# A change to a kernel

A Trainium2 kernel in raw Bass. Each change is traced through the code before it is run; then its result is given, and at the end why.

## The inputs

From the reference program:

~~~python
kernel_name = 'mk_gps_d2_gnn_r16_a80ff8'
~~~

The reference program's inputs, by name, type and shape:

~~~text
x: float32 [6250, 256]
src: int32 [100000]
dst: int32 [100000]
edge_weight: float32 [100000]
L0_gnn_w1: float32 [256, 256]
L0_gnn_gamma1: float32 [256]
L0_gnn_beta1: float32 [256]
L0_gnn_w2: float32 [256, 256]
L0_gnn_eps_weight: float32 [1]
L0_gnn_gamma_h: float32 [256]
L0_gnn_beta_h: float32 [256]
L0_mix_wq: float32 [256, 256]
L0_mix_bq: float32 [256]
L0_mix_wk: float32 [256, 256]
L0_mix_bk: float32 [256]
L0_mix_wv: float32 [256, 256]
L0_mix_bv: float32 [256]
L0_mix_wo: float32 [256, 256]
L0_mix_bo: float32 [256]
L0_ffn_router_w: float32 [32, 256]
L0_ffn_router_b: float32 [32]
L0_ffn_W1: float32 [32, 256, 64]
L0_ffn_b1: float32 [32, 64]
L0_ffn_W2: float32 [32, 64, 256]
L0_ffn_b2: float32 [32, 256]
L1_gnn_W1: float32 [256, 256]
L1_gnn_b1: float32 [256]
L1_gnn_W2: float32 [256, 256]
L1_gnn_b2: float32 [256]
L1_mix_W_qk: float32 [2, 256, 256]
L1_mix_b_qk: float32 [2, 256]
L1_mix_W_v: float32 [256, 256]
L1_mix_b_v: float32 [256]
L1_mix_gamma: float32 [256]
L1_mix_beta: float32 [256]
L1_ffn_W_fx: float32 [256, 512]
L1_ffn_b_fx: float32 [512]
L1_ffn_W_x: float32 [256, 512]
L1_ffn_b_x: float32 [512]
L1_ffn_W_slice: float32 [64, 64]
L1_ffn_b_slice: float32 [64]
L1_ffn_W_q: float32 [64, 64]
L1_ffn_W_k: float32 [64, 64]
L1_ffn_W_v: float32 [64, 64]
L1_ffn_W_out: float32 [512, 256]
L1_ffn_b_out: float32 [256]
L1_ffn_temperature: float32 [1, 8, 1, 1]
~~~

## The kernel

This version passes the check below. Parts that the changes do not touch are left out, as marked.

~~~python
from contextlib import ExitStack
import concourse.bass as bass
from concourse import mybir
F32 = mybir.dt.float32
I32 = mybir.dt.int32
BF16 = mybir.dt.bfloat16
ALU = mybir.AluOpType
ACT = mybir.ActivationFunctionType
AX = mybir.AxisListType
N, E, D = 6250, 100000, 256
P = 128
C = D // P
# ... lines 13 to 21 left out
WIN = 128
# ... lines 23 to 26 left out
HEADS, EXPERTS, HID = 8, 32, 64
# ... lines 28 to 81 left out
def pe_turn(kit, eng, bank, src, tiles, done):
    for j, w in enumerate(tiles):
        for c in range(C):
            ins = eng.transpose(bank[:, c * BODY + j * P:c * BODY + j * P + w],
                                src[0:w, j, c * P:(c + 1) * P], kit.ident[0:w, 0:w])
# ... lines 87 to 157 left out
def stage_setup(nc, kit, a, d):
    k = kit
    with Stage(nc, kit) as st:
# ... lines 161 to 175 left out
        with nc.Block() as block:
# ... lines 177 to 212 left out
            def _(pool):
# ... lines 214 to 218 left out
                pool.memset(k.ident[:], 0.0).then_inc(idn, 1)
# ... lines 220 to 226 left out
                pool.affine_select(out=k.ident[:], in_=k.ident[:], compare_op=ALU.not_equal, fill=1.0, base=0,
# ... lines 228 to 238 left out
                pool.iota(k.iota_i[:], [[1, P]], base=0, channel_multiplier=0).then_inc(idn, 1)
# ... lines 240 to 249 left out
            def _(dve):
# ... lines 251 to 256 left out
                then(dve.tensor_copy(k.iota[:], k.iota_i[:]))
# ... lines 258 to 264 left out
                then(dve.tensor_scalar(okc[0:NG, 2:3], okc[0:NG, 1:2], float(WIN - 1), None, ALU.is_le))
# ... lines 266 to 294 left out
            def _(pe):
# ... lines 296 to 304 left out
                for x in (esrc, edst, rel, eew):
                    for u in range(0, GT, 4):
                        b = go()
                        for q in range(4):
                            ins = pe.transpose(b[:, q * NG:(q + 1) * NG], x[0:NG, (u + q) * P:(u + q + 1) * P], k.ident[0:NG, 0:NG])
                        ins.then_inc(tdone, 1)
                b = go()
                pe.transpose(b[0:1, 0:NG], okc[0:NG, 0:1], k.ident[0:NG, 0:NG]).then_inc(tdone, 1)
# ... lines 313 to 315 left out
                for x in (raw["L0_gnn_w1"], raw["L0_gnn_w2"]):
                    for c in range(C):
                        b = go()
                        for o in range(C):
                            ins = pe.transpose(b[:, o * P:(o + 1) * P], x[:, o, c * P:(c + 1) * P], k.ident[:])
                        ins.then_inc(tdone, 1)
                for c in range(C):
                    b = go()
                    pe.transpose(b[:, 0:EXPERTS], rraw[:, c * P:(c + 1) * P], k.ident[0:EXPERTS, 0:EXPERTS]).then_inc(tdone, 1)
# ... lines 325 to 375 left out
class LinearAttention:
# ... lines 377 to 419 left out
    def engine(self, sp=None, act=None, dve=None, pe=None):
# ... lines 421 to 518 left out
    def turn_A(self):
# ... lines 520 to 523 left out
        for c in range(C):
            for bank, o in ((2, 0), (5, 1)):
                pe.transpose(k.bank[bank][:, c * P:(c + 1) * P], self.A[:, c, o * P:(o + 1) * P], k.ident[:])
            ins = pe.transpose(k.bank[6][0:1, c * P:(c + 1) * P], self.A[:, c, D:D + 1], k.ident[:])
# ... lines 528 to 531 left out
        for bank, o in ((2, 0), (5, 1)):
# ... lines 533 to 639 left out
    def turn_back(self, v, _):
# ... lines 641 to 645 left out
        for j, w in enumerate(self.tiles(v)):
            for c in range(C):
                ins = pe.transpose(k.bank[6][0:w, j * D + c * P:j * D + (c + 1) * P], self.s[:, c, j * P:j * P + w], k.ident[:])
# ... lines 649 to 661 left out
class Between:
# ... lines 663 to 702 left out
    def engine(self, sp=None, act=None, dve=None, pe=None):
# ... lines 704 to 710 left out
        sp, j, u, before = self.e_sp, n % self.XN, n % self.KEYS, n - self.XN
# ... lines 712 to 784 left out
    def spread(self):
        pe, k = self.e_pe, self.k
        pe.wait_ge(self.mb_done, 1)
        for c in range(C):
            ins = pe.matmul(k.bank[4][:, c * P:(c + 1) * P], self.mb[:, c, :], k.ident[:], start=True, stop=True)
# ... lines 790 to 867 left out
    def turn_t(self, i, w):
        pe, k = self.e_pe, self.k
        wait(pe, self.t_done, i + 1)
        for c in range(C):
            ins = pe.transpose(k.bank[6][:, c * P:c * P + w], self.t[i % self.T][0:w, c * P:(c + 1) * P], k.ident[0:w, 0:w])
# ... lines 873 to 888 left out
    def turn_A(self):
# ... lines 890 to 892 left out
        for c in range(C):
            for o in range(C):
                ins = pe.transpose(k.bank[2 + o][:, c * P:(c + 1) * P], self.A[:, c, o * P:(o + 1) * P], k.ident[:])
# ... lines 896 to 945 left out
class Slices:
# ... lines 947 to 972 left out
    def engine(self, sp=None, act=None, dve=None, pe=None):
# ... lines 974 to 1008 left out
    def turn2(self, i, w):
# ... lines 1010 to 1013 left out
        for c in range(C):
            ins = pe.transpose(k.bank[2][:, c * P:c * P + w], self.xn[i % self.XN][0:w, c * P:(c + 1) * P], k.ident[0:w, 0:w])
# ... lines 1016 to 1021 left out
    def mix(self, i, w):
# ... lines 1023 to 1027 left out
        for c in range(C):
            ins = pe.matmul(k.bank[2][0:w, c * P:(c + 1) * P], self.h[i % 2][:, c, 0:w], k.ident[:], start=False, stop=(c == C - 1))
# ... lines 1030 to 1040 left out
        ins.then_inc(self.stat_done, 1)
        wait(dve, self.stat_done, i + 1)
        wait(dve, self.xn3_done, i)
        dve.bn_aggr(self.mv[0:w, :], self.stat[0:w, :, :].rearrange("p c s -> p (c s)")).then_inc(self.mv_done, 1)
    def root(self, i, w):
        act, k = self.e_act, self.k
        wait(act, self.mv_done, i + 1)
        wait(act, self.rs_done, i)
        act.activation(self.sd[0:w, :], self.mv[0:w, 1:2], ACT.Sqrt, bias=k.eps[0:w, :]).then_inc(self.sd_done, 1)
    def normalise(self, i, w):
        dve, x3, xn3 = self.e_dve, self.x3(i, w), self.xn3[i % self.LG]
        wait(dve, self.sd_done, i + 1)
        wait(dve, self.xn3_done, i)
        dve.reciprocal(self.rs[0:w, :], self.sd[0:w, :]).then_inc(self.rs_done, 1)
        wait(dve, self.rs_done, i + 1)
        wait(dve, self.summed, i - self.LG + 1)
        dve.tensor_scalar(xn3[0:w, :].rearrange("p (c n) -> p c n", c=C), x3, self.mv[0:w, 0:1], self.rs[0:w, :], ALU.subtract, ALU.mult).then_inc(self.xn3_done, 1)
    def turn3(self, i, w):
        pe, k = self.e_pe, self.k
        wait(pe, self.xn3_done, i + 1)
        for c in range(C):
            ins = pe.transpose(k.bank[2][:, c * P:c * P + w], self.xn3[i % self.LG][0:w, c * P:(c + 1) * P], k.ident[0:w, 0:w])
        ins.then_inc(self.turned3, 1)
    def copy_xnT3(self, i, w):
        act = self.e_act
        wait(act, self.turned3, i + 1)
        wait(act, self.lg_psum, i - 1)
        act.activation(self.xnT3[i % 2][:, :, 0:w], chunks(self.k.bank[2])[:, :, 0:w], ACT.Copy).then_inc(self.xnT3_done, 1)
    def logits(self, i, w):
        pe, k = self.e_pe, self.k
        wait(pe, self.xnT3_done, i + 1)
        wait(pe, self.lg_done, i)
        wait(pe, self.swT_done, i - 1)
        for c in range(C):
            ins = pe.matmul(k.bank[6][0:w, :], self.xnT3[i % 2][:, c, 0:w], k.wxs[:, c, :], start=(c == 0), stop=(c == C - 1))
        ins.then_inc(self.lg_psum, 1)
    def below_max(self, i, w):
        dve, k, lg, mx = self.e_dve, self.k, self.lg[i % self.LG], self.mx[i % 2]
        wait(dve, self.lg_psum, i + 1)
        wait(dve, self.summed, i - self.LG + 1)
        wait(dve, self.sw_turned, i - self.LG + 1)
        dve.tensor_tensor(lg[0:w, :], k.bank[6][0:w, :], k.bxs[0:w, :], ALU.add).then_inc(self.lg_done, 1)
        wait(dve, self.lg_done, i + 1)
        dve.tensor_reduce(mx[0:w, :], self.heads(lg, w), AX.X, ALU.max).then_inc(self.mx_done, 1)
        wait(dve, self.mx_done, i + 1)
        dve.tensor_tensor(self.heads(lg, w), self.heads(lg, w), self.over(mx, w), ALU.subtract).then_inc(self.sub_done, 1)
    def exp(self, i, w):
        act, lg = self.e_act, self.lg[i % self.LG]
        wait(act, self.sub_done, i + 1)
        act.activation(lg[0:w, :], lg[0:w, :], ACT.Exp).then_inc(self.e_done, 1)
    def weights(self, i, w):
        dve, lg = self.e_dve, self.lg[i % self.LG]
        wait(dve, self.e_done, i + 1)
        wait(dve, self.sw_done, i)
        dve.tensor_reduce(self.tot[0:w, :], self.heads(lg, w), AX.X, ALU.add).then_inc(self.tot_done, 1)
        wait(dve, self.tot_done, 2 * i + 1)
        dve.reciprocal(self.tot[0:w, :], self.tot[0:w, :]).then_inc(self.tot_done, 1)
        wait(dve, self.tot_done, 2 * i + 2)
        dve.tensor_tensor(self.heads(lg, w), self.heads(lg, w), self.over(self.tot, w), ALU.mult).then_inc(self.sw_done, 1)
    def sums(self, i, w):
        pe, k, lg = self.e_pe, self.k, self.lg[i % self.LG]
        wait(pe, self.sw_done, i + 1)
        last = i == NTILE - 1
        for q in range(HEADS * SLICES // P):
            sw = lg[0:w, q * P:(q + 1) * P]
            ins = pe.matmul(k.bank[3 + q // 2][:, q % 2 * D:(q % 2 + 1) * D], sw, self.xn3[i % self.LG][0:w, :], start=(i == 0 and q % 2 == 0), stop=last and q % 2 == 1)
        ins.then_inc(self.summed, 1)
    def turn_sw(self, i, w):
        pe, k, lg = self.e_pe, self.k, self.lg[i % self.LG]
        wait(pe, self.sw_done, i + 1)
        wait(pe, self.lg_done, min(i + 2, NTILE))
        for q in range(HEADS * SLICES // P):
            ins = pe.transpose(k.bank[6][:, q * P:q * P + w], lg[0:w, q * P:(q + 1) * P], k.ident[0:w, 0:w])
        ins.then_inc(self.sw_turned, 1)
    def copy_swT(self, i, w):
        act = self.e_act
        wait(act, self.sw_turned, i + 1)
        wait(act, self.stored[i % 2], 16 * (i // 2))
        for q in range(HEADS * SLICES // P):
            ins = act.activation(self.swT[i % 2][:, q, 0:w], self.k.bank[6][:, q * P:q * P + w], ACT.Copy, accum_out=self.k.norms[:, q, i:i + 1])
# ... lines 1121 to 1127 stand in the diff
        side = side_of(st, a, d)
        g = [st.sb(f"g{r}", [P, GT, GW]) for r in range(RING)]
        m = [st.sb(f"m{r}", [P, GT, P]) for r in range(ONEHOTS)]
        eq = [st.sb(f"eq{r}", [P, GT, P], BF16) for r in range(ONEHOTS)] if count else []
        s = [st.sb(f"s{h}", [P, SW]) for h in range(2)]
        drow = st.sb("drow", [P, P], I32)
        ndup = st.sb("ndup", [P, 1])
        sidx = st.sb("sidx", [P, 1], I32)
        gathered = [[st.pool_dma(f"gathered{r}_{h}") for h in range(2)] for r in range(RING)]
        m_done, multiplied, copied, window_turned, acc_added, ones_set = (
            st.sem(n) for n in ("m_done", "multiplied", "copied", "window_turned", "acc_added", "ones_set"))
        blank, cleared, row_loaded, dup_done, idx_done, weighted, row_done, scattered, at_loaded, at_turned = (
            st.sem(n) for n in ("blank", "cleared", "row_loaded", "dup_done", "idx_done", "weighted", "row_done", "scattered", "at_loaded", "at_turned"))
        gsp, gact, gpool, fetched = st.sem("gsp"), st.sem("gact"), st.sem("gpool"), st.pool_dma("fetched")
        NB = NG // 2
        ROUNDS = max(NB + 1, NTILE + side.longest)
        def at_step(steps, name, i):
            for fn, lag in steps.get(name, ()):
                if 0 <= i - lag < NTILE:
                    fn(i - lag, width(i - lag))
        def main_sp(sp):
            for i in range(NTILE):
                side.move(i, width(i))
        def main_pool(pool):
            for n in range(NG):
                for u in range(GT):
                    if u % 4 == 0:
                        wait(pool, multiplied, 2 * (n - RING) + u // 4 + 1)
                    t = n * GT + u
                    pool.indirect_dma_start(g[n % RING][:, u, 0:D], None, table, bass.IndirectOffsetOnAxis(ap=k.src_i[:, t:t + 1], axis=0)).then_inc(gathered[n % RING][u // 4], 16)
        def main_act(act):
            def copy(n):
                wait(act, multiplied, 2 * (n + 1))
                wait(act, window_turned, n - 1)
                act.activation(s[n % 2][:], k.bank[n % 2][:, 0:SW], ACT.Copy).then_inc(copied, 1)
            for i in range(ROUNDS):
                for slot in range(2 * GT):
                    if slot == 1 and 0 < i <= NB:
                        copy(2 * i - 1)
                    if slot == 9 and i < NB:
                        copy(2 * i)
                    at_step(side.act, slot, i)
        def main_dve(dve):
            def prepare(n):
                if n >= NG:
                    return
                r = n % ONEHOTS
                wait(dve, multiplied, 2 * (n - ONEHOTS + 1))
                for u in range(GT):
                    t = n * GT + u
                    if count:
                        dve.tensor_scalar(eq[r][:, u, :], k.iota[:], k.rel_f[:, t:t + 1], None, ALU.is_equal)
                    ins = dve.tensor_scalar(m[r][:, u, :], k.iota[:], k.rel_f[:, t:t + 1], k.ew_f[:, t:t + 1], ALU.is_equal, ALU.mult)
                ins.then_inc(m_done, 1)
            def finish(n):
                base = dve.value_load(k.base_i[0:1, n:n + 1], min_val=0, max_val=N)
                wait(dve, window_turned, n + 1)
                wait(dve, acc_added, n)
                if count:
                    to = k.dinv[0:2, bass.ds(base, WIN)]
                    dve.tensor_tensor(to, k.bank[7][0:2, D:D + WIN], to, ALU.add)
                at = k.accT[:, :, bass.ds(base, WIN)]
                dve.tensor_tensor(at, chunks(k.bank[7]), at, ALU.add).then_inc(acc_added, 1)
            if count:
                for r in range(RING):
                    ins = dve.memset(g[r][:, :, D:D + 1], 1.0)
                ins.then_inc(ones_set, 1)
            prepare(0)
            prepare(1)
            for i in range(ROUNDS):
                for h in range(2):
                    at_step(side.dve, (h, "a"), i)
                    prepare(2 * i + h + 2)
                    if 0 < 2 * i + h <= NG:
                        finish(2 * i + h - 1)
                        if side.follows and h == 0:
                            wait(dve, acc_added, 2 * i)
                    at_step(side.dve, (h, "b"), i)
        def main_pe(pe):
            def turn_window(n):
                wait(pe, copied, n + 1)
                wait(pe, acc_added, n)
                if count:
                    pe.transpose(k.bank[7][0:2, D:D + WIN], s[n % 2][:, D:SW], k.ident[:])
                for c in range(C):
                    ins = pe.transpose(k.bank[7][:, c * P:(c + 1) * P], s[n % 2][:, c * P:(c + 1) * P], k.ident[:])
                ins.then_inc(window_turned, 1)
            def tile(n, u):
                r, o, b = n % RING, n % ONEHOTS, k.bank[n % 2]
                if u == 0:
                    wait(pe, m_done, n + 1)
# ... lines 1219 to 1224 stand in the diff
                if count:
                    ins = pe.matmul(b[:, GW:SW], eq[o][:, u, :], k.ones_b[:, 0:1], start=False, stop=(u == GT - 1))
                if u % 4 == 3:
                    ins.then_inc(multiplied, 1)
            for i in range(ROUNDS):
                for slot in range(2 * GT):
                    n = 2 * i + slot // GT
                    if n < NG:
                        tile(n, slot % GT)
                    if slot % GT == 3 and 0 < n <= NG:
                        turn_window(n - 1)
                    at_step(side.pe, slot, i)
        def tiles_of_edges(eng, body):
            body(0)
            with eng.Fori(1, NET) as t:
                body(t)
        def tiles_of_nodes(eng, body):
            body(0)
            with eng.Fori(1, NTILE - 1) as t:
                body(t)
            body(NTILE - 1)
        gx = g[0][:, 0, 0:D]
        flat = lambda t: t[:].rearrange("p u d -> p (u d)")[:, 0:AW]
        gw, r = flat(g[1]), flat(g[2])
        ma, mb = m[0][:, 0, :], m[1][:, 0, :]
        gidx = st.sb("gidx", [P, 1], I32)
        def general_sp(sp):
            sp.wait_ge(blank, 1)
            for n in range(NTILE):
                sp.dma_start(d.acc[n * P:(n + 1) * P, :], r).then_inc(cleared, 16)
            def body(t):
                wait(sp, m_done, t, gsp)
                wait(sp, dup_done, 2 * t, gsp)
                sp.dma_start(drow[:], bass.AP(tensor=d.dst.tensor, offset=t * P, ap=[[0, P], [1, P]])).then_inc(row_loaded, 16)
            tiles_of_edges(sp, body)
            sp.wait_ge(scattered, 16 * NET)
            def back(t):
                wait(sp, acc_added, t, gsp)
                sp.dma_start(gw, tile_rows(d.acc, t, P)).then_inc(at_loaded, 16)
            tiles_of_nodes(sp, back)
        def general_pool(pool):
            pool.wait_ge(cleared, 16 * NTILE)
            def body(t):
                wait(pool, idx_done, t + 1, gpool)
                wait(pool, weighted, t, gpool)
                pool.indirect_dma_start(gx, None, table, bass.IndirectOffsetOnAxis(ap=gidx[:], axis=0)).then_inc(fetched, 16)
                wait(pool, row_done, t + 1, gpool)
                wait(pool, scattered, 16 * t, gpool)
                pool.indirect_dma_start(d.acc, bass.IndirectOffsetOnAxis(ap=sidx[:], axis=0), r, None,
                                        bounds_check=N - 1, oob_is_err=False, compute_op=ALU.add).then_inc(scattered, 16)
            tiles_of_edges(pool, body)
            pool.wait_ge(scattered, 16 * NET)
        def general_act(act):
            def body(t):
                wait(act, multiplied, t, gact)
                wait(act, fetched, 16 * (t + 1), gact)
                act.activation(gw[:, 0:D], gx, ACT.Copy, scale=k.ew_f[:, bass.ds(t, 1)])
                act.activation(gw[:, D:D + 1], k.ew_f[:, bass.ds(t, 1)], ACT.Copy)
                act.activation(gw[:, D + 1:AW], k.ones[:, 0:1], ACT.Copy).then_inc(weighted, 1)
            tiles_of_edges(act, body)
        def general_dve(dve):
            dve.memset(r, 0.0).then_inc(blank, 1)
            dve.wait_ge(cleared, 16 * NTILE)
            def body(t):
                wait(dve, weighted, t)
                dve.tensor_copy(gidx[:], k.src_i[:, bass.ds(t, 1)]).then_inc(idx_done, 1)
                wait(dve, multiplied, t)
                wait(dve, row_loaded, 16 * (t + 1))
                dve.tensor_scalar(ma, drow[:], k.dst_f[:, bass.ds(t, 1)], None, ALU.is_equal).then_inc(m_done, 1)
                wait(dve, dup_done, 2 * t)
                wait(dve, m_done, t + 1)
                dve.tensor_tensor(mb, ma, k.tri[:], ALU.mult).then_inc(dup_done, 1)
                wait(dve, dup_done, 2 * t + 1)
                wait(dve, row_done, t)
                dve.tensor_reduce(ndup[:], mb, AX.X, ALU.add).then_inc(dup_done, 1)
                wait(dve, dup_done, 2 * t + 2)
                wait(dve, scattered, 16 * t)
                dve.scalar_tensor_tensor(out=sidx[:], in0=ndup[:], scalar=FAR, in1=k.dst_f[:, bass.ds(t, 1)], op0=ALU.mult, op1=ALU.add)
                wait(dve, multiplied, t + 1)
                dve.tensor_copy(r, k.bank[0][:, 0:AW]).then_inc(row_done, 1)
            tiles_of_edges(dve, body)
            def back(t):
                w = width(t)
                wait(dve, at_turned, t + 1)
                wait(dve, acc_added, t)
                if count:
                    dve.tensor_copy(k.dinv[0:2, bass.ds(t * P, w)], k.bank[1][0:2, D:D + w])
# ... lines 1312 to 1318 left out
        def general_pe(pe):
# ... lines 1320 to 1325 left out
            def back(t):
                wait(pe, at_loaded, 16 * (t + 1))
                wait(pe, acc_added, t)
                if count:
                    pe.transpose(k.bank[1][0:2, D:D + P], gw[:, D:AW], k.ident[:])
                for c in range(C):
                    ins = pe.transpose(k.bank[1][:, c * P:(c + 1) * P], gw[:, c * P:(c + 1) * P], k.ident[:])
# ... lines 1333 to 1397 left out
def stage_gnn_first(nc, kit, a, d):
    k = kit
    with Stage(nc, kit) as st:
# ... lines 1401 to 1415 left out
        with nc.Block() as block:
# ... lines 1417 to 1454 left out
            def _(pe):
                for i in range(NBLK):
# ... lines 1457 to 1463 left out
                    if 0 <= h < HEADS:
                        wait(pe, wfirst, 16 * 6)
                        wait(pe, wxT_done, h)
                        for c in range(C):
                            ins = pe.transpose(k.bank[4][0:SDIM, c * P:(c + 1) * P], wx[:, c, h * SDIM:(h + 1) * SDIM], k.ident[:])
# ... lines 1469 to 1477 left out
                for c in range(C):
                    for o in range(C):
                        ins = pe.transpose(k.bank[7][:, c * D + o * P:c * D + (o + 1) * P], raw_q[:, o, c * P:(c + 1) * P], k.ident[:])
                ins.then_inc(q_turned, 1)
                wait(pe, raised, 6)
                pe.transpose(k.bank[6][:, 0:NTILE], degt[:, 0, :], k.ident[0:NTILE, 0:NTILE]).then_inc(wd_psum, 1)
# ... lines 1484 to 1622 left out
def stage_route(nc, kit, a, d):
    k = kit
    LASTT = NTILE - 1
    with Stage(nc, kit) as st:
# ... lines 1627 to 1633 left out
        with Stage(nc, kit) as sr:
# ... lines 1635 to 1644 left out
            count = sr.sb("count", [P, EXPERTS])
# ... lines 1646 to 1667 left out
            with nc.Block() as block:
# ... lines 1669 to 1709 left out
                def _(dve):
# ... lines 1711 to 1723 left out
                    then(dve.memset(count[:], 0.0))
# ... lines 1725 to 1736 left out
                    def choose(u):
# ... lines 1738 to 1745 left out
                        then(dve.scalar_tensor_tensor(out=eq[0:w, at, :], in0=eq[0:w, at, :], scalar=-64.0, in1=over_tiles(k.iota[0:w, 0:EXPERTS], w, m), op0=ALU.mult, op1=ALU.add))
                        then(dve.tensor_reduce(first[0:w, at], eq[0:w, at, :], AX.X, ALU.min))
                        dve.tensor_tensor(one[0:w, at, :], eq[0:w, at, :], over_experts(first[0:w, at], w, m), ALU.is_equal).then_inc(one_done, 1)
                    def place(u):
# ... lines 1750 to 1756 left out
                        then(dve.tensor_tensor(eq[0:w, at, :], bank[0:w, 0:m * EXPERTS].rearrange("p (t e) -> p t e", e=EXPERTS), over_tiles(count[0:w, :], w, m), ALU.add))
                        then(dve.tensor_tensor(eq[0:w, at, :], eq[0:w, at, :], one[0:w, at, :], ALU.mult))
                        dve.tensor_tensor(count[:], count[:], bank[:, 4 * EXPERTS:5 * EXPERTS], ALU.add).then_inc(counted, 1)
# ... lines 1760 to 1764 left out
                    dve.scalar_tensor_tensor(out=k.tail_row[:], in0=k.iota[0:1, 0:EXPERTS], scalar=float(REGION * P), in1=count[0:1, :], op0=ALU.mult, op1=ALU.add).then_inc(tails_known, 1)
                    then(dve.tensor_scalar(pages_i[:], count[:], float(P - 1), None, ALU.add))
# ... lines 1767 to 1785 left out
                def _(pe):
                    def turn_back(u):
                        wait(pe, r_done, u.n + 1)
                        wait(pe, x1_done, u.n - 1)
                        for j, w in enumerate(u.tiles):
                            for c in range(C):
                                ins = pe.transpose(k.bank[6 + u.n % 2][0:w, j * D + c * P:j * D + (c + 1) * P], rT[u][:, c, j * P:j * P + w], k.ident[:])
# ... lines 1793 to 1824 left out
                    pe.transpose(k.bank[0][0:1, P:P + SORTED], tab[0:SORTED, 0:1], k.ident[0:SORTED, 0:SORTED])
                    pe.transpose(k.bank[0][0:1, 2 * P:2 * P + SORTED], tab[0:SORTED, 1:2], k.ident[0:SORTED, 0:SORTED]).then_inc(tab_turned, 1)
        stage_experts(nc, kit, a, d, one, rank, tstart, tails)
def stage_experts(nc, kit, a, d, one, rank, tstart, tails):
# ... lines 1829 to 1831 left out
    with Stage(nc, kit) as st:
# ... lines 1833 to 1852 left out
        with nc.Block() as block:
# ... lines 1854 to 1875 left out
            def _(pe):
                pe.wait_ge(padded, 2 * DEEP + 2)
                def turn(t):
# ... lines 1879 to 1881 left out
                    for c in range(C):
                        ins = pe.transpose(k.bank[j][:, c * P:(c + 1) * P], xt[r][:, c::C], k.ident[:])
# ... lines 1884 to 2029 left out
def stage_heads(nc, kit, a, d):
# ... lines 2031 to 2033 left out
    with Stage(nc, kit) as st:
# ... lines 2035 to 2041 left out
        with nc.Block() as block:
# ... lines 2043 to 2060 left out
            def _(pe):
                pe.wait_ge(t_read, 1)
                for c in range(NC4):
                    for o in range(C):
                        pe.transpose(k.bank[o][:, c * P:(c + 1) * P], Tt[:, c, o * P:(o + 1) * P], k.ident[:])
                    ins = pe.transpose(k.bank[2][0:1, c * P:(c + 1) * P], Tt[:, c, D:D + 1], k.ident[:])
# ... lines 2067 to 2081 left out
        with nc.Block() as block:
            @block.tensor
            def _(pe):
# ... lines 2085 to 2100 left out
                for h in range(HEADS):
                    ins = pe.transpose(b[6][0:SLICES, hs(h)], at[:, h, :], k.ident[0:SLICES, 0:SLICES])
# ... lines 2103 to 2203 left out
def build(nc, a, out):
    HS = HEADS * SLICES
    with ExitStack() as ctx:
# ... lines 2207 to 2212 left out
        k.bank = [ctx.enter_context(nc.psum_tensor(f"bank{b}", [P, 512], F32)) for b in range(8)]
# ... lines 2214 to 2224 left out
        k.ident = sb("ident", [P, P])
# ... lines 2226 to 2229 left out
        k.iota = sb("iota", [P, P])
# ... lines 2231 to 2267 left out
        with ExitStack() as early:
# ... lines 2269 to 2273 left out
            stage_aggregate(nc, k, a, d, d.xn, LinearAttention, count=True)
# ... lines 2275 to 2332 left out
~~~

## The check

Each version is built for the chip and then run in the instruction-level simulator with its race detector on. The run must end, and the outputs must be finite and agree with the reference within bounds. A version can fail by a data race, a semaphore race, a deadlock, NaN or inf, wrong values, a read of memory that it has not written, or a refusal by the build. The simulator fills memory that was never written with NaN and refuses most reads of bytes that still belong to an earlier tile. The race detector takes semaphore waits and drains, with what follows from them, as order. Queue order serves between TensorE's matmuls and transposes, except in the row-tile case below; on another engine it does not order a compute instruction's write after an earlier compute instruction's read, whatever the distance. It also counts as data races, when nothing orders them, two engines on one PSUM bank and 32-partition quadrant, reads included; two matmuls from different row tiles of one tiling mode into one bank and quadrant; and two Pool instructions in which different Q7 cores both read or both write the same 16 partitions, the cores being counted from each operand's start partition. A wait on an engine's compute instruction covers its earlier compute instructions. Most reads of SBUF or PSUM bytes last written under another tensor's name are refused, padding included.

## Change 1, to the kernel above

~~~diff
--- before.py
+++ after.py
@@ -1121,7 +1121,7 @@
         ins.then_inc(self.swT_done, 1)
 def stage_aggregate(nc, kit, a, d, table, side_of, count=False):
     k = kit
-    RING, ONEHOTS = 4 if count else 5, 3
+    RING, ONEHOTS, FILL = 4 if count else 5, 3, 8
     GW = D + 1 if count else D
     SW = GW + 1 if count else D
     with Stage(nc, kit) as st:
@@ -1219,6 +1219,9 @@
                     wait(pe, copied, n - 1)
                     if count:
                         wait(pe, ones_set, 1)
+                if u == 0:
+                    for _ in range(FILL):
+                        pe.matmul(b[:, 512 - P:512], k.ident[:], k.iota[:], start=True, stop=True)
                 if u % 4 == 0:
                     wait(pe, gathered[r][u // 4], 64 * (n // RING + 1))
                 ins = pe.matmul(b[:, 0:GW], m[o][:, u, :], g[r][:, u, :], start=(u == 0), stop=(u == GT - 1 and not count))
~~~

### Trace

1. Hunk 1: `RING, ONEHOTS, FILL` adds the local constant 8; RING stays 4 or 5 and ONEHOTS 3. Hunk 2: in `tile(n, u)` at `u == 0`, eight added PE matmuls write `b[:, 512 - P:512]`, columns 384..511 of bank `n % 2`, from `k.ident` (stationary) and `k.iota` (moving), with `start=True, stop=True`. No semaphore, tile or tag changes.

2. Hunk 1 in use: the three names unpack from `4 if count else 5, 3, 8`, which is a 3-tuple, since the conditional covers only its first element. `FILL` appears in the printed lines only in the new loop. This closes.

3. Operand legality. `k.ident` is `sb("ident", [P, P])` and `k.iota` is `sb("iota", [P, P])`, while `k.iota_i` is the separate integer source converted by `tensor_copy`. The helper's body is left out, but `k.ident` already serves as a moving operand beside F32 data in `mix` and `spread`. Contraction is 128, output is 128 partitions by 128 fp32 columns, 512 bytes from byte 1536 to 2048. That ends exactly at the bank's 2 KiB, so one bank is touched.

4. Who writes the operands? `pool.memset(k.ident[:], 0.0)` and `affine_select` fill the identity; `then(dve.tensor_copy(k.iota[:], k.iota_i[:]))` fills iota over all 128 columns. Both belong to the setup stage's block, and both tensors are allocated in `build`, outside the stages. Is PE ordered after the DVE write? `stage_aggregate` runs in a later block, and DVE `prepare` in `main_dve` reads `k.iota` as well. PE likewise takes `k.ones_b` from outside the stage with no local wait. The block's closing code is left out; the printed stages depend on it for cross-stage operands such as `k.src_i` on Pool. No printed line rewrites iota, and a DVE read beside a PE read of SBUF is not a conflict. Values are 0..127, finite.

5. Can the filler meet the ACT reader of its bank? `copy(n)` reads `k.bank[n % 2][:, 0:SW]`, and disjoint columns would not help, since the Trainium skill's PSUM page puts the hazard at bank and quadrant. The filler follows `wait(pe, copied, n - 1)` in program order. n=0 and n=1: banks 0 and 1 have no earlier reader in this loop. n=2: `copied >= 1`, so copy(0) of bank 0 has finished. n=50: `copied >= 49`, so copies 0..48 are done, and copy(48) is the last reader of bank 0. The last n has the same form. Meanwhile copy(n-1) may run, but it reads the other bank. The order holds.

6. Other users of banks 0 and 1? Printed side work names banks 2 to 6, and `turn_window` and `finish` use bank 7. The filler sits just before the first real matmul of the window, so it adds only a slightly earlier occupation, still behind the same `copied` wait. Side code left out could use bank 0 or 1 only against the existing stream. General-path uses of banks 0 and 1 are a separate set of functions.

7. Does `start=True` damage accumulation? The gathered tiles split at u=4 with 64 = 4 × 16, so GT is 8. Window n-2, the bank's previous group, ended at u=7 before copy(n-2), which has finished. Fillers clear the bits of the bank and set those of columns 384..511. Then the u=0 matmul into `b[:, 0:GW]` has `start=True` and clears the whole bank again. With count, GW=257 and SW=258: the eq matmul to column 257 has `start=False`, finds its bit clear and overwrites; u=1..7 accumulate. Without count, columns 0..255 behave alike. The filler condition is outside u=1..7, so no partial sum is cleared.

8. Eight fillers overwrite the same columns on TensorE. The same page states that matmuls complete in program order, and all use the full array, so row tiles do not differ. Columns 384..511 are never copied: SW is at most 258.

9. Could waiting change? The fillers carry no increment or wait. `multiplied` still gains one at u=3 and one at u=7, so copy(n)'s threshold `2 * (n + 1)` and Pool's threshold are unchanged. Running before the `gathered` wait reads no gathered buffer. No cycle or miscounted semaphore arises.

10. Weighing: the riskiest new access is the bank write beside ACT's copy, closed by `wait(pe, copied, n - 1)`; the bit clearing is closed by the u=0 `start=True` after it. Iota's cross-stage order rests on the block boundary. The fillers look like array-warming work with discarded output. The forecast is a pass.

Verdict before the run: it passes the check (chance of passing: 95 in 100).

### Result

The version passed the check.

## Why change 1 passed

A near version failed with a data race:

~~~text
PsumBankConflict: PSUM bank conflict (core 0): PE WRITE(bank7) and the earlier DVE READ(bank7) both use PSUM bank 7, partitions 0-31, and nothing orders them: the earlier instruction is DVE instruction #275 and engine PE is only synchronized with DVE instructions through #257.
Prior Instruction I-5556 : DVE TensorTensor out=[dt.float32@accT_set:R[DVE_tmp_5557][[12800, 128], [6400, 2], [1, 128]]] in=[dt.float32@bank7_set:[[512, 128], [1, 256]], dt.float32@accT_set:R[DVE_tmp_5557][[12800, 128], [6400, 2], [1, 128]]] op=AluOpType.add  update:S[acc_added_3]++1
[cut]
~~~

From that version to this one:

~~~diff
--- before.py
+++ after.py
@@ -1122,5 +1122,5 @@
 def stage_aggregate(nc, kit, a, d, table, side_of, count=False):
     k = kit
-    RING, ONEHOTS, FILL = 4 if count else 5, 3, 4
+    RING, ONEHOTS, FILL = 4 if count else 5, 3, 8
     GW = D + 1 if count else D
     SW = GW + 1 if count else D
@@ -1220,4 +1220,7 @@
                     if count:
                         wait(pe, ones_set, 1)
+                if u == 0:
+                    for _ in range(FILL):
+                        pe.matmul(b[:, 512 - P:512], k.ident[:], k.iota[:], start=True, stop=True)
                 if u % 4 == 0:
                     wait(pe, gathered[r][u // 4], 64 * (n // RING + 1))
@@ -1227,6 +1230,4 @@
                 if u % 4 == 3:
                     ins.then_inc(multiplied, 1)
-                    for _ in range(FILL):
-                        pe.matmul(k.bank[7][:, D + WIN:D + WIN + P], k.ident[:], k.iota[:], start=True, stop=True)
             for i in range(ROUNDS):
                 for slot in range(2 * GT):
~~~

The filler could most easily break on the bank it writes. ACT reads bank `n % 2` in `act.activation(s[n % 2][:], k.bank[n % 2][:, 0:SW], ACT.Copy)`. The different columns, 384..511, give no protection: the check and the Trainium skill's PSUM page both count the bank and 32-partition quadrant.

PE passes `wait(pe, copied, n - 1)` before the filler, so copies 0..n-2 are finished, including the bank's last reader. Only copy(n-1) can still run, and it uses the other bank. The fillers' `start=True` clears the bank's written bits, but no sum is open there. The real matmul at `u == 0` then starts the group afresh.

The near version put the filler after each `then_inc(multiplied, 1)` and aimed it at `k.bank[7][:, D + WIN:D + WIN + P]`. Bank 7 is read by DVE in `finish`: `dve.tensor_tensor(at, chunks(k.bank[7]), at, ALU.add)`. That is the message's DVE instruction #275, the one updating `acc_added_3`. The guard for that read, `wait(pe, acc_added, n)`, sits in `turn_window`. At u=3 the filler precedes the next such call, and at u=7 it follows `turn_window(n - 1)` while `finish(n - 1)` may be reading. The message says PE was synchronized with DVE only through #257. Which of the two positions it caught is not printed.

On a chip. No chip run of this version is shown, and a pass in the simulator leaves that open.

The trace in hindsight. The forecast was right. Step 5 decided it: with `copied >= n - 1`, n=2 has copy(0) finished and n=50 has copies 0..48 finished, which recounts correctly. Step 7 closed the other real risk: GT is 8, since the gathered tiles split at u=4 and 64 is four increments of 16 for each of the two halves, and the fillers all precede the group's own `start=True`.

Step 4 rested on the block boundary, whose code is left out, for the order between the setup write of `k.iota` and PE's read. Step 6 rested on side lines left out for other users of banks 0 and 1. The pass settles both for the simulator. The fillers' effect on speed is not run.

To carry over. When filler matmuls are added to a PE stream, check that every other engine's last access to that PSUM bank is waited for before them, whatever the columns, and that no accumulation group is open there when `start=True` clears the bits.
